# Conditioned mixing, low-rank sequence layer, grouped convolution and permuted block FFN

A Trainium2 kernel in Tile, and a series of changes to it. Each change is traced through the code, then its result is given.

A set-up phase turns the condition into softmax weights `att_bc` and convolution biases `ctxb`, and adds the low-rank product to the sixteen sequence weight tiles `Wp`. The loop over 32 images runs `ffn0` for image `b` beside `mixed` for image `b + 1` and `conv` and `to_positions` for image `b - 1`, with matmuls accumulating in PSUM banks that the Vector and Scalar engines empty. The convolution keeps group `r` in its own bank, with the four column chunks on four 32-partition strips, and `to_positions` transposes the result into `hT_d`. The second phase gathers permuted rows of `hT_d`, runs the up and down matmuls per block, scatters rows into `yT_d`, and adds the transposed rows to the saved `x1_d`. Pool slots and the dependencies tracked on each tile order writers and readers, since the code carries no explicit semaphore.

## The inputs

The reference program's inputs, by name, type and shape:

~~~text
x: float32 [32, 128, 2048]
cond_128: float32 [32, 128]
fside_S_0: float32 [128]
L0_cond_W0: float32 [128, 128]
L0_cond_b0: float32 [128]
L0_cond_W1: float32 [128, 128]
L0_cond_b1: float32 [128]
L0_cond_W2: float32 [128, 8]
L0_cond_b2: float32 [8]
L0_cond_weight: float32 [8, 128, 128, 1]
L0_cond_bias_k: float32 [8, 128]
L0_ffn_W: float32 [2048, 2048]
L0_ffn_bias: float32 [2048]
L0_ffn_A: float32 [16, 16, 2048]
L0_ffn_Bf: float32 [16, 2048, 16]
L0_ffn_coeffs: float32 [16]
L0_ffn_scales: float32 [16]
L1_cond_weight: float32 [128, 32, 9]
L1_cond_c_weight: float32 [128, 128]
L1_ffn_up: float32 [16, 128, 512]
L1_ffn_down: float32 [16, 512, 128]
L1_ffn_perm: int32 [2048]
~~~

## The kernel

This version passes the check below.

~~~python
from contextlib import ExitStack
import concourse.bass as bass
import concourse.tile as tile
from concourse import mybir
from concourse.masks import make_identity
from concourse._compat import with_exitstack
FP = mybir.dt.float32
I32 = mybir.dt.int32
AF = mybir.ActivationFunctionType
ALU = mybir.AluOpType
AX = mybir.AxisListType
PSUM = bass.MemoryType.PSUM
DRAM = bass.MemoryType.DRAM
P = 128
B = 32
L = 2048
NCH = L // P
NQ = 4
QW = 512
KEXP = 8
GR = 4
GC = 32
TAPS = 9
PAD = 4
NH = 16
MC = 4
GB = 4
NG = B // GB
GT = GB * P
@with_exitstack
def adaln_ffn_kernel(
    ctx: ExitStack,
    tc: tile.TileContext,
    x: bass.AP,
    condT: bass.AP,
    fsideT: bass.AP,
    W0: bass.AP,
    b0: bass.AP,
    W1: bass.AP,
    b1: bass.AP,
    W2: bass.AP,
    b2: bass.AP,
    mixT: bass.AP,
    bias_k: bass.AP,
    WT: bass.AP,
    fbias: bass.AP,
    A: bass.AP,
    BfT: bass.AP,
    coeffs: bass.AP,
    scales: bass.AP,
    convT: bass.AP,
    cwT: bass.AP,
    up: bass.AP,
    down: bass.AP,
    perm: bass.AP,
    out: bass.AP,
):
    nc = tc.nc
    dram = ctx.enter_context(tc.tile_pool(name="dram", bufs=1, space=DRAM))
    const = ctx.enter_context(tc.tile_pool(name="const", bufs=1))
    x1_d = [dram.tile([P, L], FP, name=f"x1_d{b}", tag=f"x1_d{b}") for b in range(B)]
    hT_d = [dram.tile([L, GT], FP, name=f"hT_d{g}", tag=f"hT_d{g}") for g in range(NG)]
    yT_d = [dram.tile([L, GT], FP, name=f"yT_d{g}", tag=f"yT_d{g}") for g in range(NG)]
    ident = const.tile([P, P], FP, name="ident", tag="ident")
    make_identity(nc, ident)
    idx = const.tile([P, NH], I32, name="idx", tag="idx")
    nc.sync.dma_start(idx, perm)
    with ExitStack() as s1:
        c1 = s1.enter_context(tc.tile_pool(name="c1", bufs=1))
        xp = s1.enter_context(tc.tile_pool(name="xp", bufs=3))
        ps_z = s1.enter_context(tc.tile_pool(name="ps_z", bufs=2, space=PSUM))
        ps_y = s1.enter_context(tc.tile_pool(name="ps_y", bufs=1, space=PSUM))
        ps_c = s1.enter_context(tc.tile_pool(name="ps_c", bufs=1, space=PSUM))
        ps_t = s1.enter_context(tc.tile_pool(name="ps_t", bufs=1, space=PSUM))
        Wp = [c1.tile([P, L], FP, name=f"Wp{h}", tag=f"Wp{h}") for h in range(NCH)]
        mix = c1.tile([P, KEXP, 2 * P], FP, name="mix", tag="mix")
        bias_bc = c1.tile([P, L], FP, name="bias_bc", tag="bias_bc")
        cvw = c1.tile([P, TAPS, GC], FP, name="cvw", tag="cvw")
        att_bc = c1.tile([P, B * KEXP], FP, name="att_bc", tag="att_bc")
        ctxb = c1.tile([P, GR, B], FP, name="ctxb", tag="ctxb")
        xts, yts = {}, {}
        def load_x(b):
            xt = xp.tile([P, L + 2 * PAD], FP, name=f"x_{b}", tag="x")
            nc.gpsimd.memset(xt[:, 0:PAD], 0.0)
            nc.gpsimd.memset(xt[:, PAD + L :], 0.0)
            nc.sync.dma_start(xt[:, PAD : PAD + L], x[b])
            xts[b] = xt
        with ExitStack() as s0:
            st = s0.enter_context(tc.tile_pool(name="st", bufs=1))
            sa = s0.enter_context(tc.tile_pool(name="sa", bufs=3))
            def load(name, src, shape):
                t = st.tile(shape, FP, name=name, tag=name)
                nc.sync.dma_start(t, src)
                return t
            cond_s = load("cond_s", condT, [P, B])
            w0 = load("w0", W0, [P, P])
            b0s = load("b0s", b0, [P, 1])
            w1 = load("w1", W1, [P, P])
            b1s = load("b1s", b1, [P, 1])
            w2 = load("w2", W2, [P, KEXP])
            b2s = load("b2s", b2.to_broadcast([B, KEXP]), [B, KEXP])
            co_s = load("co_s", coeffs, [P, 2])
            sc_s = load("sc_s", scales, [P, 2])
            bf = load("bf", BfT.rearrange("(c p) o -> p c o", p=P), [P, 2, L])
            load_x(0)
            nc.scalar.dma_start(mix[:, :, 0:P], mixT)
            nc.scalar.dma_start(mix[:, :, P : 2 * P], bias_k.to_broadcast([P, KEXP, P]))
            nc.scalar.dma_start(bias_bc, fbias.to_broadcast([P, L]))
            nc.scalar.dma_start(cvw, convT)
            cw4 = st.tile([P, GR, GR, GC], FP, name="cw4", tag="cw4")
            fb4 = st.tile([P, GR], FP, name="fb4", tag="fb4")
            for c in range(GR):
                nc.scalar.dma_start(cw4[:, :, c, :], cwT.rearrange("d (r o) -> d r o", r=GR))
                nc.scalar.dma_start(fb4[c * GC : (c + 1) * GC, :], fsideT)
            p0 = ps_y.tile([P, QW], FP, name="p0", tag="y")
            nc.tensor.matmul(p0[:, :B], lhsT=w0, rhs=cond_s, start=True, stop=True)
            h0 = st.tile([P, B], FP, name="h0", tag="h0")
            nc.scalar.activation(h0, p0[:, :B], AF.Gelu, bias=b0s)
            p1 = ps_y.tile([P, QW], FP, name="p1", tag="y")
            nc.tensor.matmul(p1[:, :B], lhsT=w1, rhs=h0, start=True, stop=True)
            h1 = st.tile([P, B], FP, name="h1", tag="h1")
            nc.scalar.activation(h1, p1[:, :B], AF.Gelu, bias=b1s)
            p2 = ps_y.tile([P, QW], FP, name="p2", tag="y")
            nc.tensor.matmul(p2[:B, :KEXP], lhsT=h1, rhs=w2, start=True, stop=True)
            lg = st.tile([B, KEXP], FP, name="lg", tag="lg")
            nc.vector.tensor_tensor(lg, p2[:B, :KEXP], b2s, ALU.add)
            mx = st.tile([B, 1], FP, name="mx", tag="mx")
            nc.vector.tensor_reduce(mx, lg, AX.X, ALU.max)
            nc.vector.tensor_scalar(lg, lg, mx, None, ALU.subtract)
            ex = st.tile([B, KEXP], FP, name="ex", tag="ex")
            nc.scalar.activation(ex, lg, AF.Exp)
            sm = st.tile([B, 1], FP, name="sm", tag="sm")
            nc.vector.tensor_reduce(sm, ex, AX.X, ALU.add)
            rs = st.tile([B, 1], FP, name="rs", tag="rs")
            nc.vector.reciprocal(rs, sm)
            att = st.tile([B, KEXP], FP, name="att", tag="att")
            nc.vector.tensor_scalar(att, ex, rs, None, ALU.mult)
            adiag = st.tile([B, B, KEXP], FP, name="adiag", tag="adiag")
            nc.vector.tensor_tensor(
                adiag,
                ident[:B, :B].unsqueeze(2).to_broadcast([B, B, KEXP]),
                att.unsqueeze(1).to_broadcast([B, B, KEXP]),
                ALU.mult,
            )
            ones = st.tile([B, P], FP, name="ones", tag="ones")
            nc.gpsimd.memset(ones, 1.0)
            p3 = ps_y.tile([P, QW], FP, name="p3", tag="y")
            nc.tensor.matmul(
                p3[:, : B * KEXP], lhsT=ones, rhs=adiag.rearrange("b c k -> b (c k)"),
                start=True, stop=True,
            )
            nc.vector.tensor_copy(att_bc, p3[:, : B * KEXP])
            p4 = ps_t.tile([P, QW], FP, name="p4", tag="t")
            for r in range(GR):
                nc.tensor.matmul(
                    p4[:, r * B : (r + 1) * B],
                    lhsT=cw4[:, r].rearrange("d c o -> d (c o)"),
                    rhs=cond_s, start=True, stop=True,
                )
            for r in range(GR):
                nc.vector.tensor_scalar(
                    ctxb[:, r, :], p4[:, r * B : (r + 1) * B], fb4[:, r : r + 1], None, ALU.add
                )
            wsc = st.tile([P, 2], FP, name="wsc", tag="wsc")
            nc.vector.tensor_tensor(wsc, co_s, sc_s, ALU.mult)
            for c in range(2):
                nc.vector.tensor_scalar(bf[:, c], bf[:, c], wsc[:, c : c + 1], None, ALU.mult)
            for h in range(NCH):
                at = sa.tile([P, 2, P], FP, name=f"at_{h}", tag="at")
                nc.sync.dma_start(
                    at, A[:, h * P : (h + 1) * P].rearrange("(c p) i -> p c i", p=P)
                )
                nc.sync.dma_start(Wp[h], WT[h * P : (h + 1) * P, :])
                for q in range(NQ):
                    cols = bass.ts(q, QW)
                    pw = ps_z.tile([P, QW], FP, name=f"pw_{h}_{q}", tag="z")
                    for c in range(2):
                        nc.tensor.matmul(
                            pw, lhsT=at[:, c, :], rhs=bf[:, c, cols], start=(c == 0), stop=(c == 1)
                        )
                    nc.vector.tensor_tensor(Wp[h][:, cols], pw, Wp[h][:, cols], ALU.add)
        yp = s1.enter_context(tc.tile_pool(name="yp", bufs=8))
        sp = s1.enter_context(tc.tile_pool(name="sp", bufs=2))
        hp = s1.enter_context(tc.tile_pool(name="hp", bufs=1))
        def mix_weights(b):
            ag = sp.tile([P, 2 * P], FP, name=f"ag_{b}", tag="ag")
            k0 = b * KEXP
            nc.vector.tensor_scalar(ag, mix[:, 0], att_bc[:, k0 : k0 + 1], None, ALU.mult)
            for k in range(1, KEXP):
                nc.vector.scalar_tensor_tensor(
                    ag, mix[:, k], att_bc[:, k0 + k : k0 + k + 1], ag, ALU.mult, ALU.add
                )
            return ag
        def mixed(b, q, ag):
            py = ps_y.tile([P, 4, P], FP, name=f"py_{b}_{q}", tag="y")
            for j in range(4):
                c0 = PAD + (4 * q + j) * P
                nc.tensor.matmul(
                    py[:, j], lhsT=xts[b][:, c0 : c0 + P], rhs=ag[:, 0:P], start=True, stop=True
                )
            yt = yp.tile([P, 4, P], FP, name=f"yt_{b}_{q}", tag="yt")
            nc.vector.tensor_tensor(
                yt, py, ag[:, P : 2 * P].unsqueeze(1).to_broadcast([P, 4, P]), ALU.add
            )
            yts[b, q] = yt
        def add_bias(b):
            xi = xts[b][:, PAD : PAD + L]
            nc.gpsimd.tensor_tensor(xi, xi, bias_bc, ALU.add)
        def ffn0(b, q):
            pz = ps_z.tile([P, QW], FP, name=f"pz_{b}_{q}", tag="z")
            for h in range(NCH):
                nc.tensor.matmul(
                    pz,
                    lhsT=yts[b, h // 4][:, h % 4, :],
                    rhs=Wp[h][:, bass.ts(q, QW)],
                    start=(h == 0), stop=(h == NCH - 1),
                )
            xi = xts[b][:, PAD + q * QW : PAD + (q + 1) * QW]
            nc.vector.tensor_tensor(xi, pz, xi, ALU.add)
        def conv(b):
            pcs = [ps_c.tile([P, QW], FP, name=f"pc_{b}_{r}", tag=f"c{r}") for r in range(GR)]
            for k in range(TAPS):
                for c in range(NQ):
                    for r in range(GR):
                        rows = slice(r * GC, (r + 1) * GC)
                        nc.tensor.matmul(
                            pcs[r][c * GC : (c + 1) * GC, :],
                            lhsT=cvw[rows, k, :],
                            rhs=xts[b][rows, c * QW + k : c * QW + k + QW],
                            start=(k == 0), stop=(k == TAPS - 1),
                        )
            cos = []
            for r in range(GR):
                co = sp.tile([P, QW], FP, name=f"co_{b}_{r}", tag=f"co{r}", bufs=1)
                nc.scalar.activation(co, pcs[r], AF.Identity, bias=ctxb[:, r, b : b + 1])
                cos.append(co)
            return cos
        def to_positions(b, cos):
            ht = hp.tile([P, NCH, P], FP, name=f"ht_{b}", tag="ht")
            hv = ht.rearrange("p (c s) (r o) -> p r s c o", s=4, r=GR)
            for r in range(GR):
                pt = ps_t.tile([P, 4, P], FP, name=f"pt_{b}_{r}", tag="t")
                for s in range(4):
                    nc.tensor.transpose(pt[:, s], cos[r][:, s * P : (s + 1) * P], ident)
                src = pt.rearrange("p s (c o) -> p s c o", c=NQ)
                if r % 2:
                    nc.scalar.copy(hv[:, r], src)
                else:
                    nc.vector.tensor_copy(hv[:, r], src)
            g, j = b // GB, b % GB
            nc.sync.dma_start(
                hT_d[g][:, j * P : (j + 1) * P].rearrange("(n p) t -> p n t", p=P), ht
            )
        ag = mix_weights(0)
        for q in range(NQ):
            mixed(0, q, ag)
        add_bias(0)
        load_x(1)
        cos = None
        for b in range(B):
            more = b + 1 < B
            if more:
                ag = mix_weights(b + 1)
            for q in range(NQ):
                ffn0(b, q)
                if more:
                    mixed(b + 1, q, ag)
                if q == 0 and b > 0:
                    cos = conv(b - 1)
                if q == 1 and b > 0:
                    to_positions(b - 1, cos)
                    if b + 2 <= B:
                        pass
                if q == 1 and b + 2 < B:
                    load_x(b + 2)
            if more:
                add_bias(b + 1)
            nc.sync.dma_start(x1_d[b], xts[b][:, PAD : PAD + L])
        cos = conv(B - 1)
        to_positions(B - 1, cos)
    wpool = ctx.enter_context(tc.tile_pool(name="wpool", bufs=1))
    tp = ctx.enter_context(tc.tile_pool(name="tp", bufs=4))
    gp = ctx.enter_context(tc.tile_pool(name="gp", bufs=2))
    yl = ctx.enter_context(tc.tile_pool(name="yl", bufs=1))
    op = ctx.enter_context(tc.tile_pool(name="op", bufs=3))
    ps_u = ctx.enter_context(tc.tile_pool(name="ps_u", bufs=3, space=PSUM))
    ps_d = ctx.enter_context(tc.tile_pool(name="ps_d", bufs=2, space=PSUM))
    ps_o = ctx.enter_context(tc.tile_pool(name="ps_o", bufs=3, space=PSUM))
    ups, downs = [], []
    for h in range(NH):
        u = wpool.tile([P, MC * P], FP, name=f"up{h}", tag=f"up{h}")
        nc.sync.dma_start(u, up[h])
        d = wpool.tile([P, MC, P], FP, name=f"dn{h}", tag=f"dn{h}")
        nc.scalar.dma_start(d, down[h].rearrange("(c p) d -> p c d", p=P))
        ups.append(u)
        downs.append(d)
    def ffn_up(g, h):
        t = tp.tile([P, GT], FP, name=f"t_{g}_{h}", tag="t")
        nc.gpsimd.indirect_dma_start(
            out=t, out_offset=None, in_=hT_d[g],
            in_offset=bass.IndirectOffsetOnAxis(ap=idx[:, h : h + 1], axis=0),
        )
        gl = gp.tile([P, MC, GT], FP, name=f"gl_{g}_{h}", tag="gl")
        for m in range(MC):
            pu = ps_u.tile([P, GT], FP, name=f"pu_{g}_{h}_{m}", tag="u")
            nc.tensor.matmul(
                pu, lhsT=ups[h][:, m * P : (m + 1) * P], rhs=t, start=True, stop=True
            )
            nc.scalar.activation(gl[:, m], pu, AF.Gelu)
        return gl
    def ffn_down(g, h, gl):
        pd = ps_d.tile([P, GT], FP, name=f"pd_{g}_{h}", tag="d")
        for m in range(MC):
            nc.tensor.matmul(
                pd, lhsT=downs[h][:, m], rhs=gl[:, m], start=(m == 0), stop=(m == MC - 1)
            )
        y = tp.tile([P, GT], FP, name=f"y_{g}_{h}", tag="y")
        nc.vector.tensor_copy(y, pd)
        nc.gpsimd.indirect_dma_start(
            out=yT_d[g], out_offset=bass.IndirectOffsetOnAxis(ap=idx[:, h : h + 1], axis=0),
            in_=y, in_offset=None,
        )
    yqs, x2s = {}, {}
    def load_back(g):
        for q in range(NQ):
            yq = yl.tile([P, 4, GT], FP, name=f"yq_{g}_{q}", tag=f"yq{q}")
            nc.sync.dma_start(
                yq, yT_d[g][q * QW : (q + 1) * QW, :].rearrange("(s p) t -> p s t", p=P)
            )
            yqs[g, q] = yq
    def load_x1(g, j):
        xo = op.tile([P, L], FP, name=f"xo_{g}_{j}", tag="xo")
        nc.sync.dma_start(xo, x1_d[g * GB + j])
        x2s[g, j] = xo
    def finish(g, j):
        xo = x2s.pop((g, j))
        for q in range(NQ):
            po = ps_o.tile([P, QW], FP, name=f"po_{g}_{j}_{q}", tag="o")
            for s in range(4):
                nc.tensor.transpose(
                    po[:, s * P : (s + 1) * P], yqs[g, q][:, s, j * P : (j + 1) * P], ident
                )
            cols = bass.ts(q, QW)
            nc.vector.tensor_tensor(xo[:, cols], po, xo[:, cols], ALU.add)
        nc.sync.dma_start(out[g * GB + j], xo)
    before = None
    for g in range(NG):
        for h in range(NH):
            gl = ffn_up(g, h)
            if before is not None:
                ffn_down(*before)
            before = (g, h, gl)
            if g > 0:
                if h == 0:
                    load_back(g - 1)
                if h % 3 == 1 and h // 3 < GB:
                    load_x1(g - 1, h // 3)
                if h % 3 == 0 and 1 <= h // 3 <= GB:
                    finish(g - 1, h // 3 - 1)
    ffn_down(*before)
    load_back(NG - 1)
    for j in range(GB):
        load_x1(NG - 1, j)
        finish(NG - 1, j)
def kernel(**inputs):
    import numpy as np
    import concourse.bacc as bacc
    from concourse.bass_utils import run_bass_kernel_spmd
    a = {k: np.asarray(v) for k, v in inputs.items()}
    laid = {
        "x": a["x"],
        "condT": a["cond_128"].T,
        "fsideT": a["fside_S_0"].reshape(GR, GC).T,
        "W0": a["L0_cond_W0"],
        "b0": a["L0_cond_b0"].reshape(P, 1),
        "W1": a["L0_cond_W1"],
        "b1": a["L0_cond_b1"].reshape(P, 1),
        "W2": a["L0_cond_W2"],
        "b2": a["L0_cond_b2"].reshape(1, KEXP),
        "mixT": a["L0_cond_weight"][..., 0].transpose(2, 0, 1),
        "bias_k": a["L0_cond_bias_k"].reshape(1, KEXP, P),
        "WT": a["L0_ffn_W"].T,
        "fbias": a["L0_ffn_bias"].reshape(1, L),
        "A": a["L0_ffn_A"].reshape(2 * P, L),
        "BfT": a["L0_ffn_Bf"].transpose(0, 2, 1).reshape(2 * P, L),
        "coeffs": np.repeat(a["L0_ffn_coeffs"], 16).reshape(2, P).T,
        "scales": np.repeat(a["L0_ffn_scales"], 16).reshape(2, P).T,
        "convT": a["L1_cond_weight"].reshape(GR, GC, GC, TAPS).transpose(0, 2, 3, 1).reshape(P, TAPS, GC),
        "cwT": a["L1_cond_c_weight"].T,
        "up": a["L1_ffn_up"],
        "down": a["L1_ffn_down"],
        "perm": a["L1_ffn_perm"].reshape(NH, P).T,
    }
    nc = bacc.Bacc("TRN2", target_bir_lowering=False, num_devices=1)
    arrays, args = {}, []
    for name, v in laid.items():
        v = np.ascontiguousarray(v)
        arrays[f"in_{name}"] = v
        args.append(
            nc.dram_tensor(f"in_{name}", v.shape, mybir.dt.from_np(v.dtype), kind="ExternalInput").ap()
        )
    args.append(nc.dram_tensor("out_0", (B, P, L), FP, kind="ExternalOutput").ap())
    with tile.TileContext(nc) as tc:
        adaln_ffn_kernel(tc, *args)
    r = run_bass_kernel_spmd(nc, [arrays], core_ids=[0])
    return r.results[0]["out_0"]
~~~

## The check

Each version is built for the chip and then run in the instruction-level simulator with its race detector on. The run must end, and the outputs must be finite and agree with the reference within bounds. A version can fail by a data race (a PSUM bank conflict among them), a semaphore race, a deadlock, NaN or inf, wrong values, a read of memory that it has not written, or a refusal by the build. The simulator fills memory that was never written with NaN and refuses most reads of bytes that still belong to an earlier tile. Tile gives a tile its slot at its first write; tiles of one tag take their slots in the order in which the code first writes them, while other ready work may be reordered; a deadlock over slots is found when the kernel is built.

## Change 1, to the kernel above

~~~diff
--- before.py
+++ after.py
@@ -237,16 +237,14 @@
             return cos
         def to_positions(b, cos):
             ht = hp.tile([P, NCH, P], FP, name=f"ht_{b}", tag="ht")
-            hv = ht.rearrange("p (c s) (r o) -> p r s c o", s=4, r=GR)
-            for r in range(GR):
-                pt = ps_t.tile([P, 4, P], FP, name=f"pt_{b}_{r}", tag="t")
+            for q in range(NQ):
+                pt = ps_t.tile([P, 4, P], FP, name=f"pt_{b}_{q}", tag="t")
                 for s in range(4):
-                    nc.tensor.transpose(pt[:, s], cos[r][:, s * P : (s + 1) * P], ident)
-                src = pt.rearrange("p s (c o) -> p s c o", c=NQ)
-                if r % 2:
-                    nc.scalar.copy(hv[:, r], src)
+                    nc.tensor.transpose(pt[:, s], cos[q][:, s * P : (s + 1) * P], ident)
+                if q % 2:
+                    nc.scalar.copy(ht[:, 4 * q : 4 * q + 4], pt)
                 else:
-                    nc.vector.tensor_copy(hv[:, r], src)
+                    nc.vector.tensor_copy(ht[:, 4 * q : 4 * q + 4], pt)
             g, j = b // GB, b % GB
             nc.sync.dma_start(
                 hT_d[g][:, j * P : (j + 1) * P].rearrange("(n p) t -> p n t", p=P), ht
~~~

`to_positions` now transposes each `cos[q]` and copies the result whole into `ht[:, 4 * q : 4 * q + 4]`, in place of scattering it through the view `hv`. Two things are to be checked: whether the partitions of `cos[q]`, as `conv` fills them, are the 128 channels of column chunk `q`, and whether each `ht[:, n]` receives the positions that the DMA to `hT_d[g]` assigns to `n`.

In `conv` the matmul for chunk `c` and group `r` writes `pcs[r][c * GC : (c + 1) * GC, :]` from `rhs=xts[b][rows, c * QW + k : c * QW + k + QW]`. Partition 32*c + o of `cos[q]` is therefore channel 32*q + o over the columns of chunk c. The 128 partitions are 32 channels of group q in four chunks, and not 128 channels of chunk q.

The transpose puts position offset 128*s + p on partition p of `pt[:, s]`, with free index 32*c + o, and the copy places it in `ht[:, 4 * q : 4 * q + 4]` at n = 4*q + s. The DMA's `"(n p) t -> p n t"` sends `ht` entry (p, n) to row 128*n + p, which is position 512*q + 128*s + p.

Column 32*c + o of that row should be channel 32*c + o there. It holds channel 32*q + o at position 512*c + 128*s + p. Group and chunk are exchanged, so only the 4 of 16 blocks with c = q are right, and `ffn_up` gathers rows that mix positions and channels.

Verdict: it gives wrong values.

Result: the version gave wrong values.

~~~text
output 0 (32, 128, 2048): relative error 1.054e+00 (under 2e-2 is asked for); farthest at (0, 87, 97): -2594.093017578125 for 26655.375
~~~

## Change 2, to the kernel above

~~~diff
--- before.py
+++ after.py
@@ -33,7 +33,7 @@
     tc: tile.TileContext,
     x: bass.AP,
     condT: bass.AP,
-    fsideT: bass.AP,
+    fside: bass.AP,
     W0: bass.AP,
     b0: bass.AP,
     W1: bass.AP,
@@ -75,9 +75,9 @@
         Wp = [c1.tile([P, L], FP, name=f"Wp{h}", tag=f"Wp{h}") for h in range(NCH)]
         mix = c1.tile([P, KEXP, 2 * P], FP, name="mix", tag="mix")
         bias_bc = c1.tile([P, L], FP, name="bias_bc", tag="bias_bc")
-        cvw = c1.tile([P, TAPS, GC], FP, name="cvw", tag="cvw")
+        cvw = c1.tile([P, TAPS, P], FP, name="cvw", tag="cvw")
         att_bc = c1.tile([P, B * KEXP], FP, name="att_bc", tag="att_bc")
-        ctxb = c1.tile([P, GR, B], FP, name="ctxb", tag="ctxb")
+        ctxb = c1.tile([P, B], FP, name="ctxb", tag="ctxb")
         xts, yts = {}, {}
         def load_x(b):
             xt = xp.tile([P, L + 2 * PAD], FP, name=f"x_{b}", tag="x")
@@ -106,12 +106,12 @@
             nc.scalar.dma_start(mix[:, :, 0:P], mixT)
             nc.scalar.dma_start(mix[:, :, P : 2 * P], bias_k.to_broadcast([P, KEXP, P]))
             nc.scalar.dma_start(bias_bc, fbias.to_broadcast([P, L]))
-            nc.scalar.dma_start(cvw, convT)
-            cw4 = st.tile([P, GR, GR, GC], FP, name="cw4", tag="cw4")
-            fb4 = st.tile([P, GR], FP, name="fb4", tag="fb4")
-            for c in range(GR):
-                nc.scalar.dma_start(cw4[:, :, c, :], cwT.rearrange("d (r o) -> d r o", r=GR))
-                nc.scalar.dma_start(fb4[c * GC : (c + 1) * GC, :], fsideT)
+            nc.gpsimd.memset(cvw, 0.0)
+            for r in range(GR):
+                rows = slice(r * GC, (r + 1) * GC)
+                nc.scalar.dma_start(cvw[rows, :, rows], convT[rows])
+            cw = load("cw", cwT, [P, P])
+            fb = load("fb", fside, [P, 1])
             p0 = ps_y.tile([P, QW], FP, name="p0", tag="y")
             nc.tensor.matmul(p0[:, :B], lhsT=w0, rhs=cond_s, start=True, stop=True)
             h0 = st.tile([P, B], FP, name="h0", tag="h0")
@@ -151,16 +151,8 @@
             )
             nc.vector.tensor_copy(att_bc, p3[:, : B * KEXP])
             p4 = ps_t.tile([P, QW], FP, name="p4", tag="t")
-            for r in range(GR):
-                nc.tensor.matmul(
-                    p4[:, r * B : (r + 1) * B],
-                    lhsT=cw4[:, r].rearrange("d c o -> d (c o)"),
-                    rhs=cond_s, start=True, stop=True,
-                )
-            for r in range(GR):
-                nc.vector.tensor_scalar(
-                    ctxb[:, r, :], p4[:, r * B : (r + 1) * B], fb4[:, r : r + 1], None, ALU.add
-                )
+            nc.tensor.matmul(p4[:, :B], lhsT=cw, rhs=cond_s, start=True, stop=True)
+            nc.vector.tensor_scalar(ctxb, p4[:, :B], fb, None, ALU.add)
             wsc = st.tile([P, 2], FP, name="wsc", tag="wsc")
             nc.vector.tensor_tensor(wsc, co_s, sc_s, ALU.mult)
             for c in range(2):
@@ -179,7 +171,7 @@
                             pw, lhsT=at[:, c, :], rhs=bf[:, c, cols], start=(c == 0), stop=(c == 1)
                         )
                     nc.vector.tensor_tensor(Wp[h][:, cols], pw, Wp[h][:, cols], ALU.add)
-        yp = s1.enter_context(tc.tile_pool(name="yp", bufs=8))
+        yp = s1.enter_context(tc.tile_pool(name="yp", bufs=7))
         sp = s1.enter_context(tc.tile_pool(name="sp", bufs=2))
         hp = s1.enter_context(tc.tile_pool(name="hp", bufs=1))
         def mix_weights(b):
@@ -237,16 +229,14 @@
             return cos
         def to_positions(b, cos):
             ht = hp.tile([P, NCH, P], FP, name=f"ht_{b}", tag="ht")
-            hv = ht.rearrange("p (c s) (r o) -> p r s c o", s=4, r=GR)
-            for r in range(GR):
-                pt = ps_t.tile([P, 4, P], FP, name=f"pt_{b}_{r}", tag="t")
+            for q in range(NQ):
+                pt = ps_t.tile([P, 4, P], FP, name=f"pt_{b}_{q}", tag="t")
                 for s in range(4):
-                    nc.tensor.transpose(pt[:, s], cos[r][:, s * P : (s + 1) * P], ident)
-                src = pt.rearrange("p s (c o) -> p s c o", c=NQ)
-                if r % 2:
-                    nc.scalar.copy(hv[:, r], src)
+                    nc.tensor.transpose(pt[:, s], cos[q][:, s * P : (s + 1) * P], ident)
+                if q % 2:
+                    nc.scalar.copy(ht[:, 4 * q : 4 * q + 4], pt)
                 else:
-                    nc.vector.tensor_copy(hv[:, r], src)
+                    nc.vector.tensor_copy(ht[:, 4 * q : 4 * q + 4], pt)
             g, j = b // GB, b % GB
             nc.sync.dma_start(
                 hT_d[g][:, j * P : (j + 1) * P].rearrange("(n p) t -> p n t", p=P), ht
@@ -269,8 +259,6 @@
                     cos = conv(b - 1)
                 if q == 1 and b > 0:
                     to_positions(b - 1, cos)
-                    if b + 2 <= B:
-                        pass
                 if q == 1 and b + 2 < B:
                     load_x(b + 2)
             if more:
@@ -370,7 +358,7 @@
     laid = {
         "x": a["x"],
         "condT": a["cond_128"].T,
-        "fsideT": a["fside_S_0"].reshape(GR, GC).T,
+        "fside": a["fside_S_0"].reshape(P, 1),
         "W0": a["L0_cond_W0"],
         "b0": a["L0_cond_b0"].reshape(P, 1),
         "W1": a["L0_cond_W1"],
~~~

`cvw` becomes a zero-filled [P, TAPS, P] block-diagonal tile, `ctxb` becomes [P, B], `yp` gets seven buffers, and `to_positions` copies whole chunks, while `conv` keeps its text. Two things are to be checked: whether `cvw[rows, k, :]` gives as many output partitions as `pcs[r][c * GC : (c + 1) * GC, :]` has, and whether `ctxb[:, r, b : b + 1]` is a valid index of `ctxb`.

`cvw` is now [P, TAPS, P], so `lhsT=cvw[rows, k, :]` is 32 partitions by 128 columns. A matmul computes lhsT.T @ rhs (the Trainium skill, page "TensorE: Matmul & The Clock Gate"), which gives one output partition per column of `lhsT`, here 128. The output operand `pcs[r][c * GC : (c + 1) * GC, :]` spans GC = 32 partitions. The first call is `cos = conv(b - 1)` at b = 1, q = 0, and its first matmul, at k = c = r = 0, already sets 128 against 32. That instruction cannot be formed, so the build stops there.

`ctxb` is now [P, B], with two dimensions, while `bias=ctxb[:, r, b : b + 1]` gives three indices. This is a second fault. It stands behind all 9 * 4 * 4 = 144 matmuls of the same `conv` call, so the first matmul is met before it.

A third stands later still: `to_positions` copies `cos[q]` as the 128 channels of one chunk, while `conv` fills it with four chunks of one group. That code is reached only after `conv` returns.

Verdict: the build refuses it.

Result: the version was refused by the build.

~~~text
AssertionError: matmul output partition dimension mismatch: expected 128 (lhsT free dimension), but got 32
  line 392, in kernel: adaln_ffn_kernel(tc, *args)
  line 259, in adaln_ffn_kernel: cos = conv(b - 1)
  line 218, in conv: nc.tensor.matmul(
~~~

## Change 3, to the kernel above

~~~diff
--- before.py
+++ after.py
@@ -33,7 +33,7 @@
     tc: tile.TileContext,
     x: bass.AP,
     condT: bass.AP,
-    fsideT: bass.AP,
+    fside: bass.AP,
     W0: bass.AP,
     b0: bass.AP,
     W1: bass.AP,
@@ -75,9 +75,9 @@
         Wp = [c1.tile([P, L], FP, name=f"Wp{h}", tag=f"Wp{h}") for h in range(NCH)]
         mix = c1.tile([P, KEXP, 2 * P], FP, name="mix", tag="mix")
         bias_bc = c1.tile([P, L], FP, name="bias_bc", tag="bias_bc")
-        cvw = c1.tile([P, TAPS, GC], FP, name="cvw", tag="cvw")
+        cvw = c1.tile([P, TAPS, P], FP, name="cvw", tag="cvw")
         att_bc = c1.tile([P, B * KEXP], FP, name="att_bc", tag="att_bc")
-        ctxb = c1.tile([P, GR, B], FP, name="ctxb", tag="ctxb")
+        ctxb = c1.tile([P, B], FP, name="ctxb", tag="ctxb")
         xts, yts = {}, {}
         def load_x(b):
             xt = xp.tile([P, L + 2 * PAD], FP, name=f"x_{b}", tag="x")
@@ -106,12 +106,12 @@
             nc.scalar.dma_start(mix[:, :, 0:P], mixT)
             nc.scalar.dma_start(mix[:, :, P : 2 * P], bias_k.to_broadcast([P, KEXP, P]))
             nc.scalar.dma_start(bias_bc, fbias.to_broadcast([P, L]))
-            nc.scalar.dma_start(cvw, convT)
-            cw4 = st.tile([P, GR, GR, GC], FP, name="cw4", tag="cw4")
-            fb4 = st.tile([P, GR], FP, name="fb4", tag="fb4")
-            for c in range(GR):
-                nc.scalar.dma_start(cw4[:, :, c, :], cwT.rearrange("d (r o) -> d r o", r=GR))
-                nc.scalar.dma_start(fb4[c * GC : (c + 1) * GC, :], fsideT)
+            nc.gpsimd.memset(cvw, 0.0)
+            for r in range(GR):
+                rows = slice(r * GC, (r + 1) * GC)
+                nc.scalar.dma_start(cvw[rows, :, rows], convT[rows])
+            cw = load("cw", cwT, [P, P])
+            fb = load("fb", fside, [P, 1])
             p0 = ps_y.tile([P, QW], FP, name="p0", tag="y")
             nc.tensor.matmul(p0[:, :B], lhsT=w0, rhs=cond_s, start=True, stop=True)
             h0 = st.tile([P, B], FP, name="h0", tag="h0")
@@ -151,16 +151,8 @@
             )
             nc.vector.tensor_copy(att_bc, p3[:, : B * KEXP])
             p4 = ps_t.tile([P, QW], FP, name="p4", tag="t")
-            for r in range(GR):
-                nc.tensor.matmul(
-                    p4[:, r * B : (r + 1) * B],
-                    lhsT=cw4[:, r].rearrange("d c o -> d (c o)"),
-                    rhs=cond_s, start=True, stop=True,
-                )
-            for r in range(GR):
-                nc.vector.tensor_scalar(
-                    ctxb[:, r, :], p4[:, r * B : (r + 1) * B], fb4[:, r : r + 1], None, ALU.add
-                )
+            nc.tensor.matmul(p4[:, :B], lhsT=cw, rhs=cond_s, start=True, stop=True)
+            nc.vector.tensor_scalar(ctxb, p4[:, :B], fb, None, ALU.add)
             wsc = st.tile([P, 2], FP, name="wsc", tag="wsc")
             nc.vector.tensor_tensor(wsc, co_s, sc_s, ALU.mult)
             for c in range(2):
@@ -179,7 +171,7 @@
                             pw, lhsT=at[:, c, :], rhs=bf[:, c, cols], start=(c == 0), stop=(c == 1)
                         )
                     nc.vector.tensor_tensor(Wp[h][:, cols], pw, Wp[h][:, cols], ALU.add)
-        yp = s1.enter_context(tc.tile_pool(name="yp", bufs=8))
+        yp = s1.enter_context(tc.tile_pool(name="yp", bufs=7))
         sp = s1.enter_context(tc.tile_pool(name="sp", bufs=2))
         hp = s1.enter_context(tc.tile_pool(name="hp", bufs=1))
         def mix_weights(b):
@@ -218,35 +210,31 @@
             xi = xts[b][:, PAD + q * QW : PAD + (q + 1) * QW]
             nc.vector.tensor_tensor(xi, pz, xi, ALU.add)
         def conv(b):
-            pcs = [ps_c.tile([P, QW], FP, name=f"pc_{b}_{r}", tag=f"c{r}") for r in range(GR)]
+            pcs = [ps_c.tile([P, QW], FP, name=f"pc_{b}_{q}", tag=f"c{q}") for q in range(NQ)]
             for k in range(TAPS):
-                for c in range(NQ):
-                    for r in range(GR):
-                        rows = slice(r * GC, (r + 1) * GC)
-                        nc.tensor.matmul(
-                            pcs[r][c * GC : (c + 1) * GC, :],
-                            lhsT=cvw[rows, k, :],
-                            rhs=xts[b][rows, c * QW + k : c * QW + k + QW],
-                            start=(k == 0), stop=(k == TAPS - 1),
-                        )
+                for q in range(NQ):
+                    nc.tensor.matmul(
+                        pcs[q],
+                        lhsT=cvw[:, k, :],
+                        rhs=xts[b][:, q * QW + k : q * QW + k + QW],
+                        start=(k == 0), stop=(k == TAPS - 1),
+                    )
             cos = []
-            for r in range(GR):
-                co = sp.tile([P, QW], FP, name=f"co_{b}_{r}", tag=f"co{r}", bufs=1)
-                nc.scalar.activation(co, pcs[r], AF.Identity, bias=ctxb[:, r, b : b + 1])
+            for q in range(NQ):
+                co = sp.tile([P, QW], FP, name=f"co_{b}_{q}", tag=f"co{q}", bufs=1)
+                nc.scalar.activation(co, pcs[q], AF.Identity, bias=ctxb[:, b : b + 1])
                 cos.append(co)
             return cos
         def to_positions(b, cos):
             ht = hp.tile([P, NCH, P], FP, name=f"ht_{b}", tag="ht")
-            hv = ht.rearrange("p (c s) (r o) -> p r s c o", s=4, r=GR)
-            for r in range(GR):
-                pt = ps_t.tile([P, 4, P], FP, name=f"pt_{b}_{r}", tag="t")
+            for q in range(NQ):
+                pt = ps_t.tile([P, 4, P], FP, name=f"pt_{b}_{q}", tag="t")
                 for s in range(4):
-                    nc.tensor.transpose(pt[:, s], cos[r][:, s * P : (s + 1) * P], ident)
-                src = pt.rearrange("p s (c o) -> p s c o", c=NQ)
-                if r % 2:
-                    nc.scalar.copy(hv[:, r], src)
+                    nc.tensor.transpose(pt[:, s], cos[q][:, s * P : (s + 1) * P], ident)
+                if q % 2:
+                    nc.scalar.copy(ht[:, 4 * q : 4 * q + 4], pt)
                 else:
-                    nc.vector.tensor_copy(hv[:, r], src)
+                    nc.vector.tensor_copy(ht[:, 4 * q : 4 * q + 4], pt)
             g, j = b // GB, b % GB
             nc.sync.dma_start(
                 hT_d[g][:, j * P : (j + 1) * P].rearrange("(n p) t -> p n t", p=P), ht
@@ -269,8 +257,6 @@
                     cos = conv(b - 1)
                 if q == 1 and b > 0:
                     to_positions(b - 1, cos)
-                    if b + 2 <= B:
-                        pass
                 if q == 1 and b + 2 < B:
                     load_x(b + 2)
             if more:
@@ -370,7 +356,7 @@
     laid = {
         "x": a["x"],
         "condT": a["cond_128"].T,
-        "fsideT": a["fside_S_0"].reshape(GR, GC).T,
+        "fside": a["fside_S_0"].reshape(P, 1),
         "W0": a["L0_cond_W0"],
         "b0": a["L0_cond_b0"].reshape(P, 1),
         "W1": a["L0_cond_W1"],
~~~

The convolution becomes one full-height matmul per tap and chunk over a block-diagonal `cvw`, with `ctxb`, `fside` and `to_positions` in plain channel order and `yp` at seven buffers. Two things are to be checked: whether `cvw` holds zeros outside its four diagonal blocks and weights inside them when `conv` reads it, and whether seven `yp` slots let every `mixed` write proceed after the last `ffn0` read of its slot.

`nc.gpsimd.memset(cvw, 0.0)` writes all 9 * 128 columns of every partition. Four DMAs then write `cvw[rows, :, rows]` from `convT[rows]`, each 32 partitions by 9 taps by 32 columns. They overlap the memset's bytes, so the tracked dependency puts them behind it, and `lhsT=cvw[:, k, :]` waits for both. Column 32*r + o then carries weights only on partitions 32*r to 32*r + 31. The other 96 contribute zero times a finite `xts[b]` value, whose halo is zero-filled and whose middle is loaded. `pcs[q]` holds 128 channels, the order of `ctxb[:, b : b + 1]` and of the copies into `ht`.

`ffn0(b, q)` reads all four tiles of image b through `yts[b, h // 4]`. Those four and the three of `mixed(b + 1, 0)` to `mixed(b + 1, 2)` make seven; image b - 1's tiles had their last read in `ffn0(b - 1, 3)`. `mixed(b + 1, 3)` needs an eighth place, and the code puts it after `ffn0(b, 3)`, the last reader of image b. That reader needs no tile of image b + 1, so the wait closes no circle. The space holds too: with `yp` at 14 KiB and `cvw` at 4,608 bytes, `const`, `c1`, `xp`, `yp`, `sp` and `hp` take 206.28125 KiB per partition, of about 208 KiB usable.

Verdict: it passes the check.

Result: the version passed the check.

## Change 4, to the kernel above

~~~diff
--- before.py
+++ after.py
@@ -179,7 +179,7 @@
                             pw, lhsT=at[:, c, :], rhs=bf[:, c, cols], start=(c == 0), stop=(c == 1)
                         )
                     nc.vector.tensor_tensor(Wp[h][:, cols], pw, Wp[h][:, cols], ALU.add)
-        yp = s1.enter_context(tc.tile_pool(name="yp", bufs=8))
+        yp = s1.enter_context(tc.tile_pool(name="yp", bufs=7))
         sp = s1.enter_context(tc.tile_pool(name="sp", bufs=2))
         hp = s1.enter_context(tc.tile_pool(name="hp", bufs=1))
         def mix_weights(b):
~~~

The pool `yp`, which holds the `yt` tiles, goes from eight buffers to seven. Two things are to be checked: whether the slot that `mixed(b + 1, 3)` needs is released by readers that the code places before it, and whether all four tiles `yts[b, 0]` to `yts[b, 3]` stay intact until `ffn0(b, 3)` has read them.

`mixed(b + 1, q)` stands right after `ffn0(b, q)` in the loop over `q`, and each call writes one `yt` tile. Four slots hold image b when iteration b starts. The tiles for q = 0, 1, 2 of image b + 1 take the other three, whose previous tiles belonged to image b - 1 and were last read in `ffn0(b - 1, 3)`; at b = 0 those three are fresh. The tile for q = 3 needs a slot of image b. Its last readers are the matmuls of `ffn0(b, 3)`, one call earlier in the code. They use tiles of image b and a `ps_z` slot, which the adds into `xi` empty, and nothing that `mixed(b + 1, 3)` produces. The slot is released without a circle.

`lhsT=yts[b, h // 4][:, h % 4, :]` reads all four tiles in each of the four `ffn0(b, q)` calls. A slot is handed on only after every accessor of its tile, so none of the four changes before `ffn0(b, 3)` has read it. The write of `yts[b + 1, 3]` merely waits for that call's matmuls.

Verdict: it passes the check.

Result: the version passed the check.

## Change 5, on top of change 3

~~~diff
--- before.py
+++ after.py
@@ -171,7 +171,7 @@
                             pw, lhsT=at[:, c, :], rhs=bf[:, c, cols], start=(c == 0), stop=(c == 1)
                         )
                     nc.vector.tensor_tensor(Wp[h][:, cols], pw, Wp[h][:, cols], ALU.add)
-        yp = s1.enter_context(tc.tile_pool(name="yp", bufs=7))
+        yp = s1.enter_context(tc.tile_pool(name="yp", bufs=8))
         sp = s1.enter_context(tc.tile_pool(name="sp", bufs=2))
         hp = s1.enter_context(tc.tile_pool(name="hp", bufs=1))
         def mix_weights(b):
~~~

The pool `yp` goes from seven buffers back to eight, beside the [P, TAPS, P] tile `cvw`. Two things are to be checked: whether `const`, `c1`, `xp`, `yp`, `sp` and `hp` together fit in the usable SBUF of a partition, and whether the eight `yt` slots rotate so that `mixed(b + 1, q)` never takes one that `ffn0(b, q)` still reads.

`const` holds `ident`, 512 bytes per partition, and `idx`, 64 bytes: 0.5625 KiB. `c1` holds sixteen `Wp` tiles of 8 KiB, `mix` and `bias_bc` at 8 KiB each, `cvw` at 9 * 128 * 4 = 4,608 bytes, `att_bc` at 1 KiB and `ctxb` at 128 bytes: 149.625 KiB. `xp` takes 3 * 2,056 * 4 bytes, 24.09375 KiB. `yp` takes eight slots of 2 KiB, 16 KiB. `sp` takes 2 KiB for `ag` and 8 KiB for `co0` to `co3`. The sum is 200.28125 KiB.

The Trainium skill, page "SBUF — State Buffer", gives 224 KiB less 16 KiB of descriptor scratch, about 208 KiB. Some 7.7 KiB remain, while `ht` in `hp` needs 16 * 128 * 4 bytes, 8 KiB. `st` and `sa` are already closed and free nothing more. `hp` is opened last of the six, so it is the pool that cannot be placed.

The tile of `mixed(b + 1, q)` comes eight after that of `mixed(b - 1, q)`, last read in `ffn0(b - 1, 3)`. The rotation holds, but the build ends on the missing space.

Verdict: the build refuses it.

Result: the version was refused by the build.

~~~text
ValueError: Not enough space for pool "hp" with 8 kb per partition, max_allocated=0 in MemoryType.SB. There was 7.5625 kb per partition left
  Pool allocated at kernel.py:176
  line 390, in kernel: adaln_ffn_kernel(tc, *args)
~~~
